# A change to a kernel

A Trainium2 kernel in Tile for eight cores. Each change is traced through the code before it is run; then its result is given, and at the end why.

## The inputs

From the reference program:

~~~python
kernel_name = 'mk_seq_preln_d1_jaxref_r4_7b0c52'
~~~

The reference program's inputs, by name, type and shape, before any split over the cores:

~~~text
L0_attn_x: bfloat16 [2, 2048, 256]
L0_attn_Wq: bfloat16 [256, 256]
L0_attn_Wk: bfloat16 [256, 256]
L0_attn_Wv: bfloat16 [256, 256]
L0_attn_Wb: bfloat16 [256, 4]
L0_attn_conv_q: bfloat16 [256, 1, 4]
L0_attn_conv_k: bfloat16 [256, 1, 4]
L0_attn_conv_v: bfloat16 [256, 1, 4]
L0_attn_g: bfloat16 [64]
L0_attn_Wo: bfloat16 [256, 256]
L0_ffn_centroids: bfloat16 [8, 256]
L0_ffn_routing_bias: bfloat16 [8]
L0_ffn_Wfc_r: bfloat16 [8, 1024, 256]
L0_ffn_Wproj_r: bfloat16 [8, 256, 1024]
L0_ffn_Wfc_sh: bfloat16 [2, 1024, 256]
L0_ffn_Wproj_sh: bfloat16 [2, 256, 1024]
~~~

## The kernel

This version passes the check below. Parts that the changes do not touch are left out, as marked.

~~~python
import numpy as np
import ml_dtypes
import concourse.bass as bass
from concourse import mybir
AF = mybir.ActivationFunctionType
ALU = mybir.AluOpType
AX = mybir.AxisListType
BF = mybir.dt.bfloat16
F32 = mybir.dt.float32
GROUPS = [list(range(8))]
def input_shard_spec():
    c8 = ("core_a", "core_b", "hbm")
    return {
        "L0_ffn_Wfc_r": (c8, None, None),
        "L0_ffn_Wproj_r": (c8, None, None),
        "L0_ffn_Wfc_sh": ("core_a", ("core_b", "hbm"), None),
        "L0_ffn_Wproj_sh": ("core_a", None, ("core_b", "hbm")),
    }
def _consts():
    i = np.arange(128)
    I, J = i[:, None], i[None, :]
    b64 = (I // 64) == (J // 64)
    c = {}
    c["ident"] = np.eye(128)
    c["head"] = b64.astype(float)
    c["ones"] = np.ones((128, 128))
    hi = float(np.float32(ml_dtypes.bfloat16(64e-5)))
    c["he_hi"] = b64 * hi
    c["he_lo"] = b64 * (64e-5 - hi)
    low = ((I // 64) == (J // 64)) & (J < I)
    m8 = ((I // 8) == (J // 8)) & (J < I)
    c["nl8"] = -(m8.astype(float))
    c["nu8"] = -(m8.T.astype(float))
    c["off8t"] = -((low & ((I // 16) == (J // 16)) & ((I // 8) != (J // 8))).T.astype(float))
    c["off16"] = -((low & ((I // 16) != (J // 16))).astype(float))
    c["idm2"] = -2 * np.eye(128)
    c["tri"] = (I < J).astype(float)
    c["sel4"] = np.stack([(i == r) for r in (0, 1, 64, 65)], 1).astype(float)
    c["chunk2"] = np.stack([(i // 64 == r) for r in (0, 1)], 1).astype(float)
    off = {}
    cols = []
    pos = 0
    for k, v in c.items():
        off[k] = (pos, v.shape[1])
        cols.append(v)
        pos += v.shape[1]
    return np.concatenate(cols, 1).astype(ml_dtypes.bfloat16), off
def _percore():
    t = np.zeros((8, 128, 48), np.float32)
    for r in range(8):
        b, s = r // 4, r % 4
        for q in range(8):
            m = 1.0 if (q // 4 == b and q < r) else 0.0
            t[r, :, 16 + q] = m if q else 0.0
            t[r, :, 24 + q] = m
            t[r, :, 32 + q] = (1.0 - m) if q else 0.0
        t[r, :, 8] = 1.0 if s > 0 else 0.0
        t[r, :, 40] = 1.0
        t[r, :, 41] = 1.0 if b == 1 else 0.0
        t[r, :, 42] = -3.0
    return t.reshape(8 * 128, 48)
def kernel(tc, ins, outs):
    nc = tc.nc
    x = ins["L0_attn_x"][:, :, :].flatten_outer_dims()
    cnp, coff = _consts()
    cdram = nc.inline_tensor(cnp, name="kconst")
    pdram = nc.inline_tensor(_percore(), name="kpercore")
    pid = nc.sync.partition_id()
    with (
        tc.sbuf_pool(name="sb", bufs=1) as sb,
        tc.psum_pool(name="ps", bufs=8) as pp,
    ):
        _n = [0]
        TAGS = {"ksq": "s1", "Ysb": "s1", "xn": "s2", "Pk": "s2", "diag": "s3", "lr0": "s3", "qkvT": "s4", "lr1": "s4"}
        KEEP = ("x", "pc", "cst", "x2", "xf", "xfT", "wgt", "acc", "ob", "g_sh", "g_fc0", "g_fc1", "g_pj0", "g_pj1")
        at_cm = tc.sbuf_pool(name="at", bufs=1)
        at = at_cm.__enter__()
        def T(shape, dt=BF, name="t"):
            _n[0] += 1
            return (sb if name in KEEP else at).tile(shape, dt, name=f"{name}_{_n[0]}", tag=TAGS.get(name, f"{name}_{_n[0]}"))
        def P(shape, dt=F32):
            _n[0] += 1
            return pp.tile(shape, dt, name=f"ps_{_n[0]}", tag="b")
        def H(shape, dt=F32):
            _n[0] += 1
            return pp.tile(shape, dt, name=f"ph_{_n[0]}", tag="b")
        E = mybir.EngineType
        ms = tc.manual_schedule(engines={E.PE, E.Activation, E.DVE, E.Pool})
        ms.__enter__()
        wsrc = T([128, 512], BF, "wsrc")
        nc.gpsimd.memset(wsrc[:], 0.0)
        mv = T([128, 5, 2], F32, "mv")
        nc.gpsimd.memset(mv[:], 1.0)
        eps = T([128, 1], F32, "eps")
        nc.gpsimd.memset(eps[:], 1e-5)
        z0 = T([128, 1], F32, "z0")
        nc.gpsimd.memset(z0[:], 0.0)
        x_sb = T([128, 4, 256], BF, "x")
        idt = T([128, 128], BF, "idt")
        cw_b = T([128, 3, 2, 4], BF, "cwb")
        wqkv = T([128, 3, 2, 256], BF, "wqkv")
        xh = T([3, 256], BF, "xh")
        pc = T([128, 48], F32, "pc")
        wb = T([128, 2, 4], BF, "wb")
        cst = T([128, cnp.shape[1]], BF, "cst")
        fs_n = T([128, 2, 256], BF, "fsn")
        ps_n = T([128, 2, 256], BF, "psn")
# ... lines 108 to 110 left out
        g_b = T([128, 1], BF, "gb")
        cent = T([8, 256], BF, "cent")
        rb_b = T([128, 8], BF, "rbb")
        def ld_cw(i, q):
            q.dma_start(out=cw_b[:, i], in_=ins["L0_attn_conv_" + "qkv"[i]][:, :, :].rearrange("(k p) o j -> p k (o j)", p=128))
        def ld_w(i, q):
            q.dma_start(out=wqkv[:, i], in_=ins["L0_attn_W" + "qkv"[i]][:, :].rearrange("(k p) c -> p k c", p=128))
        nc.scalar.dma_start(out=idt[:], in_=cdram[:, 0:128])
        ld_cw(1, nc.scalar)
        ld_w(1, nc.scalar)
        for hf in range(2):
            nc.sync.dma_start(out=x_sb[:, 2 * hf:2 * hf + 2],
                              in_=x[bass.ds(pid * 512 + 256 * hf, 256), :].rearrange("(t p) d -> p t d", p=128))
        nc.sync.dma_start(out=xh[:], in_=x[bass.ds((pid * 512 + 4093) % 4096, 3), :])
        ld_cw(2, nc.gpsimd)
        ld_cw(0, nc.gpsimd)
        ld_w(2, nc.sync)
        nc.sync.dma_start(out=pc[:], in_=pdram[:, :][bass.ds(pid * 128, 128), :])
        ld_w(0, nc.sync)
        nc.sync.dma_start(out=fs_n[:], in_=ins["L0_ffn_Wfc_sh"][0].rearrange("(t p) d -> p t d", p=128))
        nc.sync.dma_start(out=ps_n[:], in_=ins["L0_ffn_Wproj_sh"][0].rearrange("(t p) f -> p t f", p=128))
        nc.sync.dma_start(out=fr_n[:], in_=ins["L0_ffn_Wfc_r"][0].rearrange("(t p) d -> p t d", p=128))
        nc.sync.dma_start(out=cst[:, 128:], in_=cdram[:, 128:])
        nc.sync.dma_start(out=pr_n[:], in_=ins["L0_ffn_Wproj_r"][0].rearrange("(t p) f -> p t f", p=128))
        def C(k):
            o, w = coff[k]
            return cst[:, o:o + w]
        ident = idt[:]
        nc.scalar.preload_act_table_set("natural_log_exp_and_others")
        def warm(n, dep=None):
            wps = P([128, 512])
            for i in range(n):
                nc.tensor.matmul(wps[:], wsrc[:, 0:128], wsrc[:], start=True, stop=True)
        warm(16)
        def cp(eng, out, in_):
            if eng is nc.scalar:
                eng.copy(out, in_)
            else:
                eng.tensor_copy(out, in_)
        I32 = mybir.dt.int32
        def rsqrt(out, xin, n, np_=128, iters=2):
            y = T([128, n], F32, "nr_y")
# ... lines 153 to 155 left out
            V = nc.vector
            V.tensor_scalar(y.bitcast(I32), xin.bitcast(I32), 1, None, ALU.logical_shift_right)
            V.tensor_scalar(y.bitcast(I32), y.bitcast(I32), -1, 0x5F3759DF, ALU.mult, ALU.add)
            V.tensor_scalar(a, xin, -0.5, None, ALU.mult)
            for it in range(iters):
                V.tensor_tensor(t, y, y, ALU.mult)
                V.tensor_tensor(t, t, a, ALU.mult)
                V.scalar_tensor_tensor(out if it == iters - 1 else y, t, 1.5, y, ALU.add, ALU.mult)
        diag = T([128, 3, 2, 4, 128], BF, "diag")
        cw = T([128, 4], F32, "cw")
        nc.gpsimd.tensor_copy(cw[:], cw_b[:, 1, 0])
        for j in range(4):
            nc.scalar.activation(diag[:, 1, 0, j], ident, AF.Copy, scale=cw[:, j:j + 1])
        def diag_pool(i, ct):
            n = len(ct)
            nc.gpsimd.tensor_tensor(diag[:, i, ct[0]:ct[-1] + 1].rearrange("p a b c -> p (a b) c"),
                                    ident.unsqueeze(1).to_broadcast([128, 4 * n, 128]),
                                    cw_b[:, i, ct[0]:ct[-1] + 1].rearrange("p a b -> p (a b)").unsqueeze(2).to_broadcast([128, 4 * n, 128]),
                                    ALU.mult)
        diag_pool(1, (1,))
        diag_pool(2, (0, 1))
        diag_pool(0, (0, 1))
        nc.gpsimd.dma_start(out=wb[:], in_=ins["L0_attn_Wb"][:, :].rearrange("(k p) c -> p k c", p=128))
        nc.gpsimd.dma_start(out=wo_b[:], in_=ins["L0_attn_Wo"][:, :].rearrange("(k p) c -> p k c", p=128))
        for h in range(2):
            nc.gpsimd.dma_start(out=g_b[64 * h:64 * h + 64, :], in_=ins["L0_attn_g"][:].unsqueeze(1))
        nc.gpsimd.dma_start(out=cent[:], in_=ins["L0_ffn_centroids"][:, :])
        nc.gpsimd.dma_start(out=rb_b[:], in_=ins["L0_ffn_routing_bias"][:].partition_broadcast(128))
# ... lines 184 to 210 left out
        s_pj = T([128, 8, 256], BF, "s_pj")
        def w_sh(eng):
            pt = P([128, 2, 256], BF)
            for k in range(2):
                for f in range(2):
                    nc.tensor.transpose(pt[:, k, f * 128:f * 128 + 128], fs_n[:, f, k * 128:k * 128 + 128], ident)
            cp(eng, s_sh[:, 0], pt[:])
            pt = P([128, 2, 256], BF)
            for f in range(2):
                for k in range(2):
                    nc.tensor.transpose(pt[:, f, k * 128:k * 128 + 128], ps_n[:, k, f * 128:f * 128 + 128], ident)
            cp(eng, s_sh[:, 1], pt[:])
        def w_fc(k, eng):
            for h in range(2):
                pt = P([128, 4, 128], BF)
                for f in range(4):
                    nc.tensor.transpose(pt[:, f], fr_n[:, 4 * h + f, k * 128:k * 128 + 128], ident)
                cp(eng, s_fc[:, k, h * 512:h * 512 + 512], pt[:].rearrange("p f c -> p (f c)"))
        def w_pj(h, eng):
            pt = P([128, 2, 256], BF)
            for f in range(2):
                for k in range(2):
                    nc.tensor.transpose(pt[:, f, k * 128:k * 128 + 128], pr_n[:, k, (2 * h + f) * 128:(2 * h + f) * 128 + 128], ident)
            cp(eng, s_pj[:, 2 * h:2 * h + 2], pt[:])
        g_sh = T([128, 8, 1024], BF, "g_sh")
        g_fc = [T([128, 8, 1024], BF, "g_fc%d" % k) for k in range(2)]
        g_pj = [T([128, 8, 1024], BF, "g_pj%d" % k) for k in range(2)]
        bc_list = [(g_sh, s_sh[:].rearrange("p a b c -> p (a b c)")),
                   (g_fc[0], s_fc[:, 0]), (g_fc[1], s_fc[:, 1]),
                   (g_pj[0], s_pj[:, 0:4].rearrange("p a b -> p (a b)")),
                   (g_pj[1], s_pj[:, 4:8].rearrange("p a b -> p (a b)"))]
        def gather(dst, src):
            with tc.collective(replica_groups=GROUPS, shared_outs=[dst[:]], sems=1) as cc:
                (recv,) = cc.sems
                inc = cc.remote_dma_broadcast_einops(dst[:], src, remote_sem=recv, repeat="R p f -> S p R f")
                cc.wait_inc(recv, 16, acquire=[dst[:]])
# ... lines 247 to 277 left out
        beta = T([128, 16], F32, "beta")
        def h64(ap):
            return ap.rearrange("p t (h d) -> p (t h) d", h=4)
        def bc(ap, n):
            return ap.unsqueeze(2).to_broadcast([128, n, 64])
        def conv_tok(i, hf, dst):
            pk = P([128, 2, 256])
            for t2 in range(2):
                t = 2 * hf + t2
                for ct in range(2):
                    for j in range(4):
                        nc.tensor.matmul(pk[:, t2, ct * 128:ct * 128 + 128],
                                         qkvT[:, i, ct, t * 128 + j + 1:t * 128 + j + 129], diag[:, i, ct, j],
                                         start=(j == 0), stop=(j == 3))
            nc.scalar.activation(dst[:, 2 * hf:2 * hf + 2], pk[:], AF.Silu)
        for hf in (1, 0):
# ... lines 294 to 304 left out
        for hf in range(2):
# ... lines 306 to 327 left out
        gather(*bc_list[1])
        def H2():
            return H([128, 2, 128])
        def sq(name):
            return [T([128, 2, 128], BF, name + str(s)) for s in range(2)]
        L8, L8T, G, o8T, o16 = sq("L8"), sq("L8T"), sq("G"), sq("o8T"), sq("o16")
        AA = []
# ... lines 335 to 362 left out
        for s in range(2):
            nc.gpsimd.tensor_tensor(o16[s][:], AA[s][1][:], M2(C("off16")), ALU.mult)
        def mm(out, terms):
            for t in range(2):
                for n, (l, r) in enumerate(terms):
                    lt = l[:, t] if len(l.shape) == 3 else l
                    rt = r[:, t] if len(r.shape) == 3 else r
                    nc.tensor.matmul(out[:, t], lt, rt, start=(n == 0), stop=(n == len(terms) - 1))
        def stage(d1, t1, d2=None, t2=None):
            for s in range(2):
                p1 = H2()
# ... lines 374 to 389 left out
        Y, Q4T = sq("Y"), sq("Q4T")
        stage(Q4T, lambda s: [(P2[s][:], P2T[s][:]), (ident, ident)], Y, lambda s: [(P2T[s][:], G[s][:]), (ident, G[s][:])])
        X, XT = sq("X8"), sq("X8T")
        stage(X, lambda s: [(Q4T[s][:], Y[s][:])], XT, lambda s: [(Y[s][:], Q4T[s][:])])
        g32 = T([128, 1], F32, "g32")
        nc.vector.tensor_copy(g32[:], g_b[:])
        rb = T([128, 8], F32, "rb")
        nc.vector.tensor_copy(rb[:], rb_b[:])
        wo = T([128, 2, 256], BF, "wo")
        nc.vector.tensor_scalar(wo[:], wo_b[:], g32[:, 0:1], None, ALU.mult)
        Pm = sq("Pm")
        stage(Pm, lambda s: [(o8T[s][:], X[s][:])])
        D, DT = sq("D"), sq("DT")
        stage(DT, lambda s: [(Pm[s][:], XT[s][:]), (ident, XT[s][:])], D, lambda s: [(XT[s][:], Pm[s][:]), (ident, X[s][:])])
        N, NT = sq("N"), sq("NT")
        stage(N, lambda s: [(DT[s][:], o16[s][:])], NT, lambda s: [(o16[s][:], DT[s][:])])
        Q2T, Y2 = sq("Q2T"), sq("Y2")
        stage(Q2T, lambda s: [(N[s][:], NT[s][:]), (ident, ident)], Y2, lambda s: [(NT[s][:], D[s][:]), (ident, D[s][:])])
        Xf = sq("Xf")
        for s in range(2):
            p1 = H2()
            mm(p1, [(Q2T[s][:], Y2[s][:])])
            (nc.scalar.mul(Xf[s][:], p1[:], 3.0) if s == 0 else nc.vector.tensor_scalar(Xf[s][:], p1[:], 3.0, None, ALU.mult))
        Ysb = T([128, 4, 256], BF, "Ysb")
        Pk = T([128, 4, 256], BF, "Pk")
        Pv = T([128, 4, 256], BF, "Pv")
        pco = H([128, 2, 2, 8])
        pys = []
        for t in range(4):
            py = H([128, 256])
            nc.tensor.matmul(py[:], Xf[t // 2][:, t % 2], kn[:, t], start=True, stop=False)
            nc.tensor.matmul(py[:], C("idm2"), kn[:, t], start=False, stop=True)
            pys.append(py)
        for t in range(4):
            nc.scalar.copy(Ysb[:, t], pys[t][:])
            pv_eng = nc.gpsimd if t < 2 else nc.vector
            nc.vector.tensor_tensor(Pk[:, t], Ysb[:, t], kb[:, t], ALU.mult)
            pv_eng.tensor_tensor(Pv[:, t], Ysb[:, t], vb[:, t], ALU.mult)
        tc.keep_in_program_order(nc.scalar.preload_act_table_set("natural_log_exp_and_others"))
        for t in range(4):
            for ab, src in ((0, Pk), (1, Pv)):
                for ct in range(2):
                    nc.tensor.matmul(pco[:, ab, ct, 2 * t:2 * t + 2], src[:, t, ct * 128:ct * 128 + 128], C("chunk2"),
                                     start=True, stop=True)
        ca = T([128, 2, 8], F32, "ca")
        cb = T([128, 2, 8], F32, "cb")
        cAB = T([128, 2, 2, 9], F32, "cAB")
        cA, cB = cAB[:, 0], cAB[:, 1]
        zer = T([128, 8], F32, "zer")
        nc.gpsimd.memset(zer[:], 0.0)
        nc.gpsimd.memset(cA[:, :, 0:1], 1.0)
        nc.gpsimd.memset(cB[:, :, 0:1], 0.0)
        nc.vector.tensor_scalar(ca[:], pco[:, 0], -1.0, 1.0, ALU.mult, ALU.add)
        nc.vector.tensor_copy(cb[:], pco[:, 1])
        for ct in range(2):
            nc.vector.tensor_tensor_scan(cA[:, ct, 1:9], ca[:, ct], zer[:], 1.0, ALU.mult, ALU.add)
        for ct in range(2):
            nc.vector.tensor_tensor_scan(cB[:, ct, 1:9], ca[:, ct], cb[:, ct], 0.0, ALU.mult, ALU.add)
        exd = T([128, 8, 4], F32, "exd")
        with tc.collective(replica_groups=GROUPS, shared_outs=[exd[:]], sems=1) as cc:
            (recv,) = cc.sems
            inc = cc.remote_dma_broadcast_einops(exd[:], cAB[:].rearrange("p a c n -> p (a c) n")[:, :, 8], remote_sem=recv,
                                                 repeat="R p f -> S p R f")
            cc.wait_inc(recv, 16, acquire=[exd[:]])
        def spec(ap):
            return ap.rearrange("p k (n c) -> p k n c", c=64)[:, :, :, 0:2]
        pqs = H([128, 2, 16])
        for ct in range(2):
            nc.tensor.matmul(pqs[:, ct].rearrange("p (n c) -> p n c", c=2), C("head"),
                             qe[:, ct].rearrange("p (n c) -> p n c", c=64)[:, :, 0:2], start=True, stop=True)
        rqf = rq[:].rearrange("p k n c -> p (k n c)")
        nc.scalar.activation(rqf, pqs[:].rearrange("p k n -> p (k n)"), AF.Ln, bias=z0[:, 0:1], scale=1.0)
        nc.scalar.activation(rqf, rqf, AF.Exp, scale=-0.5)
        pvs = H([128, 2, 16])
        for ct in range(2):
            for t in range(4):
                nc.tensor.matmul(pvs[:, ct, 4 * t:4 * t + 4], vb[:, t, ct * 128:ct * 128 + 128], C("sel4"), start=True, stop=True)
        qn = T([128, 2, 8, 2], F32, "qn")
        nc.vector.tensor_tensor(qn[:], spec(qT[:]), rq[:], ALU.mult)
# ... lines 469 to 472 left out
        for ct in range(2):
            nc.tensor.matmul(pal[:], C("ones"), sp[:, ct].rearrange("p n c -> p (n c)"), start=(ct == 0), stop=(ct == 1))
        wu = T([128, 2, 2, 8, 2], F32, "wu")
        nc.vector.tensor_copy(wu[:, 0], spec(kbT[:]))
        nc.vector.tensor_copy(wu[:, 1], pvs[:].rearrange("p k (n c) -> p k n c", c=2))
        nc.vector.memset(spec(qe[:]), 1.0 / 64)
        al = T([128, 8, 3], F32, "al")
        nc.vector.tensor_tensor(al[:], pal[:].rearrange("p (n c) -> p n c", c=3), pc[:, 40:43].unsqueeze(1).to_broadcast([128, 8, 3]), ALU.mult)
        w4 = wu[:].rearrange("p i k n c -> p (i k) n c")
        tmp8 = T([128, 4, 8], F32, "tmp8")
        nc.vector.tensor_tensor(tmp8[:], w4[:, :, :, 0], al[:, :, 2].unsqueeze(1).to_broadcast([128, 4, 8]), ALU.mult)
        nc.vector.tensor_tensor(w4[:, :, :, 1], w4[:, :, :, 1], tmp8[:], ALU.add)
        for i in range(2):
            nc.vector.tensor_tensor(wu[:, i], wu[:, i], al[:, :, 0:2].unsqueeze(1).to_broadcast([128, 2, 8, 2]), ALU.mult)
        adds = wu[:, 1]
        nc.vector.tensor_tensor(spec(qT[:]), qn[:], wu[:, 0], ALU.subtract)
        w_fc(1, nc.scalar)
        gather(*bc_list[2])
        w_pj(0, nc.scalar)
        w_pj(1, nc.scalar)
        gather(*bc_list[3])
        w_pj(2, nc.scalar)
        w_pj(3, nc.scalar)
        gather(*bc_list[4])
        ev = exd[:].rearrange("p r (a c) -> p a c r", a=2)
        fAB = T([128, 2, 2, 8], F32, "fAB")
        for a in range(2):
            nc.vector.tensor_tensor(fAB[:, a], ev[:, a], pc[:, 16 + 8 * a:24 + 8 * a].unsqueeze(1).to_broadcast([128, 2, 8]), ALU.mult)
        nc.vector.tensor_tensor(fAB[:, 0], fAB[:, 0], pc[:, 32:40].unsqueeze(1).to_broadcast([128, 2, 8]), ALU.add)
        sS = T([128, 2, 8], F32, "sS")
        Sd = T([128, 2, 8], F32, "Sd")
        nc.vector.tensor_tensor_scan(sS[:].rearrange("p c r -> p (c r)"), fAB[:, 0].rearrange("p c r -> p (c r)"),
                                     fAB[:, 1].rearrange("p c r -> p (c r)"), 0.0, ALU.mult, ALU.add)
        for ct in range(2):
            nc.vector.scalar_tensor_tensor(Sd[:, ct], cA[:, ct, 0:8], sS[:, ct, 7:8], cB[:, ct, 0:8], ALU.mult, ALU.add)
        ou = [T([128, 2, 256], BF, "ou%d" % i) for i in range(2)]
        osq = [T([128, 2, 256], BF, "osq%d" % i) for i in range(2)]
        oh = [T([128, 2, 256], BF, "oh%d" % i) for i in range(2)]
        lr = [T([128, 2, 256], F32, "lr%d" % i) for i in range(2)]
        lb = [T([128, 2, 256], BF, "lb%d" % i) for i in range(2)]
        x2p = []
        st2 = T([128, 4, 6], F32, "st2")
        mv2 = T([128, 4, 2], F32, "mv2")
        ve2 = T([128, 4], F32, "ve2")
        rs2 = T([128, 4], F32, "rs2")
        for hf in range(2):
            n4 = slice(4 * hf, 4 * hf + 4)
            nc.vector.tensor_tensor(ou[hf][:].rearrange("p k (n c) -> p k n c", c=64),
                                    qT[:, :, 256 * hf:256 * hf + 256].rearrange("p k (n c) -> p k n c", c=64),
                                    Sd[:, :, n4].unsqueeze(3).to_broadcast([128, 2, 4, 64]), ALU.mult)
            so = ou[hf][:].rearrange("p k (n c) -> p k n c", c=64)[:, :, :, 0:2]
            nc.vector.tensor_tensor(so, so, adds[:, :, n4], ALU.add)
            nc.vector.tensor_tensor(osq[hf][:], ou[hf][:], ou[hf][:], ALU.mult)
        for hf in range(2):
            pss = P([128, 2, 256])
            nc.tensor.matmul(pss[:], C("he_hi"), qe[:, :, 256 * hf:256 * hf + 256], start=True, stop=False)
            nc.tensor.matmul(pss[:], C("he_lo"), qe[:, :, 256 * hf:256 * hf + 256], start=False, stop=False)
            nc.tensor.matmul(pss[:], C("head"), osq[hf][:], start=False, stop=True)
            nc.scalar.activation(lr[hf][:], pss[:], AF.Ln, bias=z0[:, 0:1], scale=1.0 / 64)
            nc.scalar.activation(lb[hf][:], lr[hf][:], AF.Exp, scale=-0.5)
            nc.vector.tensor_tensor(oh[hf][:], ou[hf][:], lb[hf][:], ALU.mult)
        for hf in range(2):
            pw = P([128, 2, 256])
            x2p.append(pw)
            for t2 in range(2):
                t = 2 * hf + t2
                nc.tensor.matmul(pw[:, t2], ident, x_sb[:, t], start=True, stop=False)
                for ct in range(2):
                    nc.tensor.matmul(pw[:, t2], oh[hf][:, ct, t2 * 128:t2 * 128 + 128], wo[:, ct], start=False, stop=(ct == 1))
            h2 = slice(2 * hf, 2 * hf + 2)
            for t in (2 * hf, 2 * hf + 1):
                nc.vector.bn_stats(st2[:, t], pw[:, t % 2])
                nc.vector.bn_aggr(mv2[:, t], st2[:, t])
            nc.scalar.activation(rs2[:, h2], mv2[:, h2, 1], AF.Ln, bias=eps[:, 0:1])
            nc.scalar.activation(rs2[:, h2], rs2[:, h2], AF.Exp, scale=-0.5)
        tc.keep_in_program_order(nc.scalar.preload_act_table_set("gelu_and_others"))
        xf = T([128, 4, 256], F32, "xf")
        xfb = T([128, 4, 256], BF, "xfb")
        xfl = T([128, 4, 256], BF, "xfl")
        xfT = T([128, 2, 512], BF, "xfT")
        xlT = T([128, 2, 512], BF, "xlT")
        pts = [H([128, 2, 128], BF) for t in range(4)]
        def xfb_t(t):
            nc.vector.tensor_scalar(xfb[:, t], x2p[t // 2][:, t % 2], mv2[:, t, 0:1], rs2[:, t:t + 1], ALU.subtract, ALU.mult)
            for k in range(2):
                nc.tensor.transpose(pts[t][:, k], xfb[:, t, k * 128:k * 128 + 128], ident)
        def xfT_t(t):
            nc.vector.tensor_copy(xfT[:, :, 128 * t:128 * t + 128], pts[t][:])
        xfb_t(0)
        xfb_t(1)
        xfT_t(0)
        xfb_t(2)
        xfT_t(1)
        xfb_t(3)
        xfT_t(2)
        xfT_t(3)
        acc = T([128, 4, 256], F32, "acc")
        for t in range(4):
            nc.vector.tensor_scalar(xf[:, t], x2p[t // 2][:, t % 2], mv2[:, t, 0:1], rs2[:, t:t + 1], ALU.subtract, ALU.mult)
            nc.gpsimd.tensor_tensor(xfl[:, t], xf[:, t], xfb[:, t], ALU.subtract)
        for hf in range(2):
            nc.vector.tensor_tensor(acc[:, 2 * hf:2 * hf + 2], x2p[hf][:], xf[:, 2 * hf:2 * hf + 2], ALU.add)
        for t in range(4):
            pt = H([128, 2, 128], BF)
            for k in range(2):
                nc.tensor.transpose(pt[:, k], xfl[:, t, k * 128:k * 128 + 128], ident)
            nc.vector.tensor_copy(xlT[:, :, 128 * t:128 * t + 128], pt[:])
        ms.__exit__(None, None, None)
        cT = T([128, 2, 8], BF, "cT")
        pt = H([128, 2, 8], BF)
        for k in range(2):
            nc.tensor.transpose(pt[:, k], cent[:, k * 128:k * 128 + 128], ident[0:8, 0:8])
        nc.vector.tensor_copy(cT[:], pt[:])
        pr = H([128, 4, 8])
        for t in range(4):
            for n, (a, k) in enumerate(((xfT, 0), (xfT, 1), (xlT, 0), (xlT, 1))):
                nc.tensor.matmul(pr[:, t], a[:, k, t * 128:t * 128 + 128], cT[:, k], start=(n == 0), stop=(n == 3))
        raw = T([128, 4, 8], F32, "raw")
        nc.vector.tensor_copy(raw[:], pr[:])
        bal = T([128, 4, 8], F32, "bal")
        nc.vector.tensor_tensor(bal[:], raw[:], rb[:].unsqueeze(1).to_broadcast([128, 4, 8]), ALU.add)
        mx = T([128, 4, 8], F32, "mx")
        for t in range(4):
            nc.vector.max(mx[:, t], bal[:, t])
        sel = T([128, 4, 8], F32, "sel")
        nc.vector.tensor_tensor(sel[:], bal[:], mx[:, :, 1:2].to_broadcast([128, 4, 8]), ALU.is_ge)
        sg = T([128, 4, 8], F32, "sg")
        nc.scalar.activation(sg[:], raw[:], AF.Tanh, scale=0.5)
        nc.vector.tensor_scalar(sg[:], sg[:], 0.5, 0.5, ALU.mult, ALU.add)
        sm = T([128, 4, 8], F32, "sm")
        nc.vector.tensor_tensor(sm[:], sg[:], sel[:], ALU.mult)
        smx = T([128, 4], F32, "smx")
        nc.vector.reduce_max(smx[:], sm[:], axis=AX.X)
        nc.vector.tensor_tensor(sm[:], sg[:], smx[:].unsqueeze(2).to_broadcast([128, 4, 8]), ALU.subtract)
        nc.scalar.activation(sm[:], sm[:], AF.Exp)
        nc.vector.tensor_tensor(sm[:], sm[:], sel[:], ALU.mult)
        ssum = T([128, 4], F32, "ssum")
        nc.vector.reduce_sum(ssum[:], sm[:], axis=AX.X)
        nc.vector.reciprocal(ssum[:], ssum[:])
        wgt = T([128, 4, 8], F32, "wgt")
        nc.vector.tensor_tensor(wgt[:], sm[:], ssum[:].unsqueeze(2).to_broadcast([128, 4, 8]), ALU.mult)
        at_cm.__exit__(None, None, None)
        wk_cm = tc.sbuf_pool(name="wk", bufs=2, reuse_waits="tile")
        wk = wk_cm.__enter__()
        def fc_w(e, k, f):
            if e < 8:
                return g_fc[k][:, e, f * 128:f * 128 + 128]
            r = (e - 8) * 4 + f // 2
            return g_sh[:, r, k * 256 + (f % 2) * 128:k * 256 + (f % 2) * 128 + 128]
        def pj_w(e, f):
            if e < 8:
                return g_pj[f // 4][:, e, (f % 4) * 256:(f % 4) * 256 + 256]
            r = (e - 8) * 4 + f // 2
            return g_sh[:, r, 512 + (f % 2) * 256:512 + (f % 2) * 256 + 256]
        for e in (8, 9, 0, 1, 2, 3, 4, 5, 6, 7):
            h = wk.tile([128, 8, 512], BF, name="h", tag="h")
            for f in range(8):
                p1 = P([128, 512])
                for k in range(2):
                    nc.tensor.matmul(p1[:], fc_w(e, k, f), xfT[:, k], start=(k == 0), stop=(k == 1))
                nc.scalar.activation(h[:, f], p1[:], AF.Gelu)
            for t in range(4):
                p2 = P([128, 256])
                for f in range(8):
                    nc.tensor.matmul(p2[:], h[:, f, t * 128:t * 128 + 128], pj_w(e, f), start=(f == 0), stop=(f == 7))
                if e >= 8:
                    nc.vector.tensor_tensor(acc[:, t], p2[:], acc[:, t], ALU.add)
                else:
                    nc.vector.scalar_tensor_tensor(acc[:, t], p2[:], wgt[:, t, e:e + 1], acc[:, t], ALU.mult, ALU.add)
        ob = T([128, 4, 256], BF, "ob")
        nc.vector.tensor_copy(ob[:], acc[:])
        of = wk.tile([128, 8, 1024], BF, name="of", tag="of", bufs=1)
        with tc.collective(replica_groups=GROUPS, shared_outs=[of[:]], sems=1) as cc:
            (recv,) = cc.sems
            cc.remote_dma_broadcast_einops(of[:], ob[:].rearrange("p t d -> p (t d)"), remote_sem=recv, repeat="R p f -> S p R f")
            cc.wait_inc(recv, 16, acquire=[of[:]])
        ofl = outs[0][:, :, :].flatten_outer_dims().rearrange("(r t p) d -> p r t d", r=8, p=128)
        nc.sync.dma_start(out=ofl, in_=of[:].rearrange("p r (t d) -> p r t d", t=4))
        wk_cm.__exit__(None, None, None)
~~~

## The check

Each version is built for the chip and then run in the instruction-level simulator with its race detector on. The run must end, and the outputs must be finite and agree with the reference within bounds. A version can fail by a data race, a semaphore race, a deadlock, NaN or inf, wrong values, a read of memory that it has not written, or a refusal by the build. The simulator fills memory that was never written with NaN and refuses most reads of bytes that still belong to an earlier tile. Tile gives a tile its slot at its first write; tiles of one tag take their slots in the order in which the code first writes them, while other ready work may be reordered; a deadlock over slots is found when the kernel is built.

## Change 1, to the kernel above

~~~diff
--- before.py
+++ after.py
@@ -35,6 +35,9 @@
     c["off16"] = -((low & ((I // 16) != (J // 16))).astype(float))
     c["idm2"] = -2 * np.eye(128)
     c["tri"] = (I < J).astype(float)
+    c["iota1"] = np.tile(np.arange(1, 129), (128, 1))
+    c["iota129"] = np.tile(np.arange(129, 257), (128, 1))
+    c["io8"] = np.tile(np.arange(8), (128, 4))
     c["sel4"] = np.stack([(i == r) for r in (0, 1, 64, 65)], 1).astype(float)
     c["chunk2"] = np.stack([(i // 64 == r) for r in (0, 1)], 1).astype(float)
     off = {}
@@ -72,7 +75,7 @@
     ):
         _n = [0]
         TAGS = {"ksq": "s1", "Ysb": "s1", "xn": "s2", "Pk": "s2", "diag": "s3", "lr0": "s3", "qkvT": "s4", "lr1": "s4"}
-        KEEP = ("x", "pc", "cst", "x2", "xf", "xfT", "wgt", "acc", "ob", "g_sh", "g_fc0", "g_fc1", "g_pj0", "g_pj1")
+        KEEP = ("x", "pc", "cst", "idt", "xf", "xfb", "xfT", "cent", "rb", "mv2", "rs2", "s_pj", "ob", "acc", "g_sh", "g_fc0", "g_fc1", "g_pj0", "g_pj1")
         at_cm = tc.sbuf_pool(name="at", bufs=1)
         at = at_cm.__enter__()
         def T(shape, dt=BF, name="t"):
@@ -493,7 +496,6 @@
         gather(*bc_list[3])
         w_pj(2, nc.scalar)
         w_pj(3, nc.scalar)
-        gather(*bc_list[4])
         ev = exd[:].rearrange("p r (a c) -> p a c r", a=2)
         fAB = T([128, 2, 2, 8], F32, "fAB")
         for a in range(2):
@@ -548,9 +550,7 @@
         tc.keep_in_program_order(nc.scalar.preload_act_table_set("gelu_and_others"))
         xf = T([128, 4, 256], F32, "xf")
         xfb = T([128, 4, 256], BF, "xfb")
-        xfl = T([128, 4, 256], BF, "xfl")
         xfT = T([128, 2, 512], BF, "xfT")
-        xlT = T([128, 2, 512], BF, "xlT")
         pts = [H([128, 2, 128], BF) for t in range(4)]
         def xfb_t(t):
             nc.vector.tensor_scalar(xfb[:, t], x2p[t // 2][:, t % 2], mv2[:, t, 0:1], rs2[:, t:t + 1], ALU.subtract, ALU.mult)
@@ -566,54 +566,12 @@
         xfb_t(3)
         xfT_t(2)
         xfT_t(3)
-        acc = T([128, 4, 256], F32, "acc")
-        for t in range(4):
-            nc.vector.tensor_scalar(xf[:, t], x2p[t // 2][:, t % 2], mv2[:, t, 0:1], rs2[:, t:t + 1], ALU.subtract, ALU.mult)
-            nc.gpsimd.tensor_tensor(xfl[:, t], xf[:, t], xfb[:, t], ALU.subtract)
-        for hf in range(2):
-            nc.vector.tensor_tensor(acc[:, 2 * hf:2 * hf + 2], x2p[hf][:], xf[:, 2 * hf:2 * hf + 2], ALU.add)
-        for t in range(4):
-            pt = H([128, 2, 128], BF)
-            for k in range(2):
-                nc.tensor.transpose(pt[:, k], xfl[:, t, k * 128:k * 128 + 128], ident)
-            nc.vector.tensor_copy(xlT[:, :, 128 * t:128 * t + 128], pt[:])
-        ms.__exit__(None, None, None)
-        cT = T([128, 2, 8], BF, "cT")
-        pt = H([128, 2, 8], BF)
-        for k in range(2):
-            nc.tensor.transpose(pt[:, k], cent[:, k * 128:k * 128 + 128], ident[0:8, 0:8])
-        nc.vector.tensor_copy(cT[:], pt[:])
-        pr = H([128, 4, 8])
-        for t in range(4):
-            for n, (a, k) in enumerate(((xfT, 0), (xfT, 1), (xlT, 0), (xlT, 1))):
-                nc.tensor.matmul(pr[:, t], a[:, k, t * 128:t * 128 + 128], cT[:, k], start=(n == 0), stop=(n == 3))
-        raw = T([128, 4, 8], F32, "raw")
-        nc.vector.tensor_copy(raw[:], pr[:])
-        bal = T([128, 4, 8], F32, "bal")
-        nc.vector.tensor_tensor(bal[:], raw[:], rb[:].unsqueeze(1).to_broadcast([128, 4, 8]), ALU.add)
-        mx = T([128, 4, 8], F32, "mx")
-        for t in range(4):
-            nc.vector.max(mx[:, t], bal[:, t])
-        sel = T([128, 4, 8], F32, "sel")
-        nc.vector.tensor_tensor(sel[:], bal[:], mx[:, :, 1:2].to_broadcast([128, 4, 8]), ALU.is_ge)
-        sg = T([128, 4, 8], F32, "sg")
-        nc.scalar.activation(sg[:], raw[:], AF.Tanh, scale=0.5)
-        nc.vector.tensor_scalar(sg[:], sg[:], 0.5, 0.5, ALU.mult, ALU.add)
-        sm = T([128, 4, 8], F32, "sm")
-        nc.vector.tensor_tensor(sm[:], sg[:], sel[:], ALU.mult)
-        smx = T([128, 4], F32, "smx")
-        nc.vector.reduce_max(smx[:], sm[:], axis=AX.X)
-        nc.vector.tensor_tensor(sm[:], sg[:], smx[:].unsqueeze(2).to_broadcast([128, 4, 8]), ALU.subtract)
-        nc.scalar.activation(sm[:], sm[:], AF.Exp)
-        nc.vector.tensor_tensor(sm[:], sm[:], sel[:], ALU.mult)
-        ssum = T([128, 4], F32, "ssum")
-        nc.vector.reduce_sum(ssum[:], sm[:], axis=AX.X)
-        nc.vector.reciprocal(ssum[:], ssum[:])
-        wgt = T([128, 4, 8], F32, "wgt")
-        nc.vector.tensor_tensor(wgt[:], sm[:], ssum[:].unsqueeze(2).to_broadcast([128, 4, 8]), ALU.mult)
         at_cm.__exit__(None, None, None)
-        wk_cm = tc.sbuf_pool(name="wk", bufs=2, reuse_waits="tile")
+        wk_cm = tc.sbuf_pool(name="wk", bufs=1, reuse_waits="tile")
         wk = wk_cm.__enter__()
+        def W(shape, dt=BF, name="w", tag=None):
+            _n[0] += 1
+            return wk.tile(shape, dt, name=f"{name}_{_n[0]}", tag=tag or f"{name}_{_n[0]}")
         def fc_w(e, k, f):
             if e < 8:
                 return g_fc[k][:, e, f * 128:f * 128 + 128]
@@ -624,24 +582,231 @@
                 return g_pj[f // 4][:, e, (f % 4) * 256:(f % 4) * 256 + 256]
             r = (e - 8) * 4 + f // 2
             return g_sh[:, r, 512 + (f % 2) * 256:512 + (f % 2) * 256 + 256]
-        for e in (8, 9, 0, 1, 2, 3, 4, 5, 6, 7):
-            h = wk.tile([128, 8, 512], BF, name="h", tag="h")
+        io8 = C("io8").rearrange("p (t e) -> p t e", t=4)
+        hs = [W([128, 8, 512], BF, "hs%d" % i) for i in range(2)]
+        def fc1_sh(i):
             for f in range(8):
                 p1 = P([128, 512])
                 for k in range(2):
-                    nc.tensor.matmul(p1[:], fc_w(e, k, f), xfT[:, k], start=(k == 0), stop=(k == 1))
-                nc.scalar.activation(h[:, f], p1[:], AF.Gelu)
+                    nc.tensor.matmul(p1[:], fc_w(8 + i, k, f), xfT[:, k], start=(k == 0), stop=(k == 1))
+                nc.scalar.activation(hs[i][:, f], p1[:], AF.Gelu)
+        ya = []
+        def fc2_sh(i, ts):
+            for t in ts:
+                if i == 0 and t % 2 == 0:
+                    ya.append(P([128, 2, 256]))
+                for f in range(8):
+                    nc.tensor.matmul(ya[t // 2][:, t % 2], hs[i][:, f, t * 128:t * 128 + 128], pj_w(8 + i, f),
+                                     start=(i == 0 and t % 2 == 0 and f == 0), stop=False)
+        V = nc.vector
+        xfl = W([128, 4, 256], BF, "xfl")
+        xlT = W([128, 2, 512], BF, "xlT")
+        cT = W([128, 2, 8], BF, "cT")
+        for t in range(4):
+            V.tensor_scalar(xf[:, t], x2p[t // 2][:, t % 2], mv2[:, t, 0:1], rs2[:, t:t + 1], ALU.subtract, ALU.mult)
+            V.tensor_tensor(xfl[:, t], xf[:, t], xfb[:, t], ALU.subtract)
+        acc = T([128, 4, 256], F32, "acc")
+        for hf in range(2):
+            V.tensor_tensor(acc[:, 2 * hf:2 * hf + 2], x2p[hf][:], xf[:, 2 * hf:2 * hf + 2], ALU.add)
+        fc1_sh(0)
+        pc8 = H([128, 2, 8], BF)
+        for k in range(2):
+            nc.tensor.transpose(pc8[:, k], cent[:, k * 128:k * 128 + 128], ident[0:8, 0:8])
+        V.tensor_copy(cT[:], pc8[:])
+        for t in range(4):
+            pt = H([128, 2, 128], BF)
+            for k in range(2):
+                nc.tensor.transpose(pt[:, k], xfl[:, t, k * 128:k * 128 + 128], ident)
+            V.tensor_copy(xlT[:, :, 128 * t:128 * t + 128], pt[:])
+        pr = H([128, 4, 8])
+        for t in range(4):
+            for n, (a, k) in enumerate(((xfT, 0), (xfT, 1), (xlT, 0), (xlT, 1))):
+                nc.tensor.matmul(pr[:, t], a[:, k, t * 128:t * 128 + 128], cT[:, k], start=(n == 0), stop=(n == 3))
+        raw = W([128, 4, 8], F32, "raw")
+        bal = W([128, 4, 8], F32, "bal")
+        mx = W([128, 4, 8], F32, "mx")
+        mi = W([128, 4, 8], mybir.dt.uint32, "mi")
+        V.tensor_tensor(bal[:], pr[:], rb[:].unsqueeze(1).to_broadcast([128, 4, 8]), ALU.add)
+        V.tensor_copy(raw[:], pr[:])
+        for t in range(4):
+            V.max(mx[:, t], bal[:, t])
+        for t in range(4):
+            V.max_index(mi[:, t], mx[:, t], bal[:, t])
+        oh2 = W([128, 2, 4, 8], F32, "oh2")
+        for j in range(2):
+            V.tensor_tensor(oh2[:, j], io8, mi[:, :, j:j + 1].to_broadcast([128, 4, 8]), ALU.is_equal)
+        sel = W([128, 4, 8], BF, "sel")
+        V.tensor_tensor(sel[:], oh2[:, 0], oh2[:, 1], ALU.add)
+        fc1_sh(1)
+        pk = H([128, 6, 8])
+        for t in range(4):
+            nc.tensor.matmul(pk[:, t], C("tri"), sel[:, t], start=True, stop=(t % 2 == 0))
+            if t % 2:
+                nc.tensor.matmul(pk[:, t], C("ones"), sel[:, t - 1], start=False, stop=True)
+        for hf in range(2):
+            for t2 in range(2):
+                nc.tensor.matmul(pk[:, 4 + hf], C("ones"), sel[:, 2 * hf + t2], start=(t2 == 0), stop=(t2 == 1))
+        rank = W([128, 4, 8], F32, "rank")
+        V.scalar_tensor_tensor(rank[:], pk[:, 0:4], 1.0, sel[:], ALU.add, ALU.mult)
+        cntf = W([1, 2, 8], F32, "cntf")
+        cmax = W([1, 8], F32, "cmax")
+        reg = W([1, 16], mybir.dt.int32, "reg")
+        V.tensor_copy(cntf[:], pk[0:1, 4:6])
+        V.tensor_tensor(cmax[:], cntf[:, 0], cntf[:, 1], ALU.max)
+        V.tensor_scalar(reg[:, 0:8], cmax[:], 128.0, 1.0, ALU.min, ALU.max)
+        V.reduce_max(reg[:, 8:9], cmax[:], axis=AX.X)
+        S1 = [W([128, 8, 128], BF, "S%d" % t) for t in range(4)]
+        SW = [W([128, 8, 128], BF, "SW%d" % t) for t in range(4)]
+        def onehot(out, t, io):
+            V.tensor_tensor(out, io.unsqueeze(1).to_broadcast([128, 8, 128]),
+                            rank[:, t].unsqueeze(2).to_broadcast([128, 8, 128]), ALU.is_equal)
+        onehot(S1[0][:], 0, C("iota1"))
+        onehot(S1[1][:], 1, C("iota1"))
+        ohr = W([128, 2, 4, 8], F32, "ohr")
+        sg = W([128, 2, 4], F32, "sg")
+        w2 = W([128, 2, 4], F32, "w2")
+        V.tensor_tensor(ohr[:], oh2[:], raw[:].unsqueeze(1).to_broadcast([128, 2, 4, 8]), ALU.mult)
+        V.reduce_sum(sg[:].rearrange("p j t -> p (j t)"), ohr[:].rearrange("p j t e -> p (j t) e"), axis=AX.X)
+        nc.scalar.activation(sg[:], sg[:], AF.Tanh, scale=0.5)
+        V.tensor_tensor(w2[:, 0], sg[:, 0], sg[:, 1], ALU.subtract)
+        nc.scalar.activation(w2[:, 0], w2[:, 0], AF.Tanh, scale=0.25)
+        V.tensor_scalar(w2[:, 1], w2[:, 0], -0.5, 0.5, ALU.mult, ALU.add)
+        V.tensor_scalar(w2[:, 0], w2[:, 0], 0.5, 0.5, ALU.mult, ALU.add)
+        V.tensor_tensor(ohr[:], oh2[:], w2[:].unsqueeze(3).to_broadcast([128, 2, 4, 8]), ALU.mult)
+        wt = W([128, 4, 8], F32, "wt")
+        V.tensor_tensor(wt[:], ohr[:, 0], ohr[:, 1], ALU.add)
+        def weigh(t):
+            nc.gpsimd.tensor_tensor(SW[t][:], S1[t][:], wt[:, t].unsqueeze(2).to_broadcast([128, 8, 128]), ALU.mult)
+        weigh(0)
+        weigh(1)
+        onehot(S1[2][:], 2, C("iota1"))
+        onehot(S1[3][:], 3, C("iota1"))
+        weigh(2)
+        weigh(3)
+        gather(*bc_list[4])
+        fc2_sh(0, range(4))
+        _, ns = nc.values_load_multi_w_load_instructions(reg[0:1, 0:8], engines=[E.PE, E.DVE, E.Activation],
+                                                         min_val=1, max_val=128)
+        RR = []
+        for eng, m in ((nc.tensor, 2), (nc.scalar, 4), (nc.vector, 4)):
+            rs_ = [eng.shape_register(i) for i in range(8)]
+            for g in range(2):
+                eng.move_shape(rs_[4 * g:4 * g + 4], [[(1, ns[4 * g + i]), (128, m)] for i in range(4)])
+            RR.append(rs_)
+        RP, RA, RV = RR
+        yT = [W([128, 4, 128], BF, "yT%d" % i) for i in range(2)]
+        for i in range(2):
+            nc.gpsimd.memset(yT[i][:], 0.0)
+        xgs, hes, Ps, ys, pys = {}, {}, {}, {}, {}
+        def fl(ap):
+            return ap.rearrange("p a b c -> p (a b) c")
+        def ex_gather(e, S):
+            pg = P([128, 2, 2, 128])
+            for hf in range(2):
+                for k in range(2):
+                    for t2 in range(2):
+                        t = 2 * hf + t2
+                        nc.tensor.matmul(pg[:, k, hf], xfb[:, t, k * 128:k * 128 + 128], S[t][:, e],
+                                         start=(t2 == 0), stop=(t2 == 1))
+            xgs[e] = W([128, 2, 2, 128], BF, "xg", tag="xg%d" % (e % 3))
+            nc.scalar.activation(fl(xgs[e][:]).shape_from_register(RA[e]), fl(pg[:]).shape_from_register(RA[e]), AF.Copy)
+        def ex_fc1(e):
+            hes[e] = W([128, 8, 2, 128], BF, "he", tag="he%d" % (e % 2))
+            for f2 in range(4):
+                p1 = P([128, 2, 2, 128])
+                for f in range(2):
+                    for k in range(2):
+                        nc.tensor.matmul(p1[:, f].shape_from_register(RP[e]), fc_w(e, k, 2 * f2 + f),
+                                         xgs[e][:, k].shape_from_register(RP[e]), start=(k == 0), stop=(k == 1))
+                nc.scalar.activation(fl(hes[e][:, 2 * f2:2 * f2 + 2]).shape_from_register(RA[e]),
+                                     fl(p1[:]).shape_from_register(RA[e]), AF.Gelu)
+        def ex_fc2(e):
+            p2 = P([128, 2, 2, 128])
+            for k in range(2):
+                for f in range(8):
+                    nc.tensor.matmul(p2[:, k].shape_from_register(RP[e]), pj_w(e, f)[:, k * 128:k * 128 + 128],
+                                     hes[e][:, f].shape_from_register(RP[e]), start=(f == 0), stop=(f == 7))
+            V.tensor_copy(yT[e % 2][:].shape_from_register(RV[e]), fl(p2[:]).shape_from_register(RV[e]))
+        def ex_P(e, S):
+            pp_ = P([128, 4, 128], BF)
             for t in range(4):
-                p2 = P([128, 256])
-                for f in range(8):
-                    nc.tensor.matmul(p2[:], h[:, f, t * 128:t * 128 + 128], pj_w(e, f), start=(f == 0), stop=(f == 7))
-                if e >= 8:
-                    nc.vector.tensor_tensor(acc[:, t], p2[:], acc[:, t], ALU.add)
-                else:
-                    nc.vector.scalar_tensor_tensor(acc[:, t], p2[:], wgt[:, t, e:e + 1], acc[:, t], ALU.mult, ALU.add)
+                nc.tensor.transpose(pp_[:, t], S[t][:, e], ident)
+            Ps[e] = W([128, 4, 128], BF, "P", tag="P%d" % (e % 4))
+            V.tensor_copy(Ps[e][:], pp_[:])
+        def ex_ytr(e):
+            py = P([128, 2, 256], BF)
+            for hf in range(2):
+                for k in range(2):
+                    nc.tensor.transpose(py[:, hf, k * 128:k * 128 + 128], yT[e % 2][:, 2 * k + hf], ident)
+            ys[e] = W([128, 2, 256], BF, "y", tag="y%d" % (e % 2))
+            nc.scalar.copy(ys[e][:], py[:])
+        def ex_scatter(e):
+            for t in range(4):
+                nc.tensor.matmul(ya[t // 2][:, t % 2], Ps[e][:, t], ys[e][:, t // 2], start=False, stop=(e == 7 and t % 2 == 1))
+        fc2_sh(1, range(0, 2))
+        ex_gather(0, S1)
+        ex_gather(1, S1)
+        fc2_sh(1, range(2, 4))
+        for e in range(10):
+            if 2 <= e:
+                ex_ytr(e - 2)
+            if e < 8:
+                ex_fc1(e)
+                ex_P(e, SW)
+            if 2 <= e:
+                ex_scatter(e - 2)
+            if 1 <= e <= 8:
+                ex_fc2(e - 1)
+            if e + 2 < 8:
+                ex_gather(e + 2, S1)
+        big = nc.values_load(reg[0:1, 8:9], min_val=0, max_val=256)
+        with tc.If(big > 128):
+            for t in range(4):
+                onehot(S1[t][:], t, C("iota129"))
+                V.tensor_tensor(SW[t][:], S1[t][:], wt[:, t].unsqueeze(2).to_broadcast([128, 8, 128]), ALU.mult)
+            yx = [P([128, 2, 256]) for hf in range(2)]
+            pf = [P([128, 2, 2, 128]) for i in range(2)]
+            pb16 = P([128, 512], BF)
+            xg = W([128, 2, 2, 128], BF, "xg", tag="xg0")
+            he = W([128, 8, 2, 128], BF, "he", tag="he0")
+            Pe = W([128, 4, 128], BF, "P", tag="P0")
+            ye = W([128, 2, 256], BF, "y", tag="y0")
+            for e in range(8):
+                for hf in range(2):
+                    for k in range(2):
+                        for t2 in range(2):
+                            t = 2 * hf + t2
+                            nc.tensor.matmul(pf[0][:, k, hf], xfb[:, t, k * 128:k * 128 + 128], S1[t][:, e],
+                                             start=(t2 == 0), stop=(t2 == 1))
+                V.tensor_copy(xg[:], pf[0][:])
+                for f2 in range(4):
+                    p1 = pf[(f2 + 1) % 2]
+                    for f in range(2):
+                        for k in range(2):
+                            nc.tensor.matmul(p1[:, f], fc_w(e, k, 2 * f2 + f), xg[:, k], start=(k == 0), stop=(k == 1))
+                    nc.scalar.activation(he[:, 2 * f2:2 * f2 + 2], p1[:], AF.Gelu)
+                for k in range(2):
+                    for f in range(8):
+                        nc.tensor.matmul(pf[1][:, k], pj_w(e, f)[:, k * 128:k * 128 + 128], he[:, f], start=(f == 0), stop=(f == 7))
+                V.tensor_copy(yT[0][:], fl(pf[1][:]))
+                for t in range(4):
+                    nc.tensor.transpose(pb16[:, 128 * t:128 * t + 128], SW[t][:, e], ident)
+                V.tensor_copy(Pe[:].rearrange("p a b -> p (a b)"), pb16[:])
+                for hf in range(2):
+                    for k in range(2):
+                        c = hf * 256 + k * 128
+                        nc.tensor.transpose(pb16[:, c:c + 128], yT[0][:, 2 * k + hf], ident)
+                V.tensor_copy(ye[:].rearrange("p a b -> p (a b)"), pb16[:])
+                for t in range(4):
+                    nc.tensor.matmul(yx[t // 2][:, t % 2], Pe[:, t], ye[:, t // 2], start=(e == 0 and t % 2 == 0),
+                                     stop=(e == 7 and t % 2 == 1))
+            for hf in range(2):
+                V.tensor_tensor(acc[:, 2 * hf:2 * hf + 2], yx[hf][:], acc[:, 2 * hf:2 * hf + 2], ALU.add)
         ob = T([128, 4, 256], BF, "ob")
-        nc.vector.tensor_copy(ob[:], acc[:])
-        of = wk.tile([128, 8, 1024], BF, name="of", tag="of", bufs=1)
+        for hf in range(2):
+            V.tensor_tensor(ob[:, 2 * hf:2 * hf + 2], ya[hf][:], acc[:, 2 * hf:2 * hf + 2], ALU.add)
+        ms.__exit__(None, None, None)
+        of = W([128, 8, 1024], BF, "of")
         with tc.collective(replica_groups=GROUPS, shared_outs=[of[:]], sems=1) as cc:
             (recv,) = cc.sems
             cc.remote_dma_broadcast_einops(of[:], ob[:].rearrange("p t d -> p (t d)"), remote_sem=recv, repeat="R p f -> S p R f")
~~~

### Trace

1. Hunks in order.
- `_consts` gains `iota1`, `iota129` (128 columns each) and `io8` (32 columns), so `cst` widens.
- `KEEP` moves `idt`, `xfb`, `cent`, `rb`, `mv2`, `rs2`, `s_pj` into pool `sb`, and drops `wgt` and `x2`.
- `gather(*bc_list[4])` moves to after the `at` pool closes.
- `xfl`, `xlT`, `acc` and the router move past `at_cm.__exit__`; `ms.__exit__` moves to after `ob`.
- `wk` becomes `bufs=1` with helper `W`.
- Dense experts become routed ones: `mi`, `oh2`, `sel`, `rank`, `reg`, one-hots `S1`/`SW`, shape registers, tags `xg0-2`, `he0-1`, `P0-3`, `y0-1`, accumulators `ya`, and a `tc.If(big > 128)` branch with `yx`, `pf`, `pb16`.
- `ob` becomes `ya + acc`, and `of` comes from `W`.

2. Constants. bf16 holds integers to 256 exactly, so 129..256 survive the cast. `io8` is `np.tile(np.arange(8), (128, 4))`, shape [128, 32], viewed as t=4 by e=8. All three lie past column 128, which `cst[:, 128:]` loads. The offsets in `coff` are computed from the same dictionary, so `sel4` and `chunk2` shift consistently.

3. Does anything read an `at` tile after that pool closes? Reads after it: `x2p` (PSUM), `mv2`, `rs2`, `xf`, `xfb`, `xfT`, `cent`, `idt`, `rb`, `cst`, the `g_*` tiles, and `s_pj` through the moved gather. Every SBUF name is in `KEEP`. `rb_b`, `wo`, `z0`, `eps` and `exd` have only earlier printed uses. `wgt` is no longer made or read. No stale read arises here.

4. Space. `sb` per partition: g tiles 81920, `xf` and `acc` 8192, `s_pj` 4096, `x`, `xfb`, `xfT`, `ob` 8192, `cst` 1702*2 = 3404, small ones about 1040; near 104 KiB. `wk`: `hs` 16384, `S1`+`SW` 16384, `of` 16384, `he` 8192, `P` 4096, `xg` 3072, `xfl`+`xlT` 4096, `yT` 2048, `y` 2048, small ones about 1600; near 73 KiB. That is about 177 KiB against roughly 208. The `at` phase loses `xfl` and `xlT` (4096 bytes) and gains 576 in `cst`; it does not grow.

5. Routing values. `V.max` gives eight sorted values and `V.max_index` their positions; columns 0 and 1 are used. `oh2[:, j]` compares `io8` with `mi`, both small integers exact in fp32. `sel` is 0 or 1. `tri` is I<J, so as lhsT it yields the exclusive prefix; odd `t` adds `ones` times `sel[t-1]`. `rank = (pk+1)*sel` is 1-based within a 256-token half, 0 when unselected, which no iota matches. The `scalar_tensor_tensor` has one PSUM input, `pk`; `sel` is in SBUF, as the Trainium skill's PSUM page requires.

6. Weights. Old: softmax of two sigmoids. New: with T the tanh of raw/2, the sigmoid difference is 0.5(T1-T2), and sigmoid of it is 0.5+0.5*tanh(0.25(T1-T2)). The code uses `scale=0.25` on `sg0-sg1`. These agree. Rounding the weights to bf16 in `SW` adds under half a percent per element.

7. `pk` bank. Six regions share one bank. Each group closes before the next `start=True`: t=1 starts with `tri`, then `ones` accumulates, then t=2 starts. Clearing bits leaves finished data intact, so the earlier regions hold.

8. Does `ya` lose its first half or accumulate stale data? For i=0, t=0, f=0 `start=True` clears the bank's bits. f=1..7 accumulate. t=1, f=0 has `start=False` on columns 256..511, whose bits are clear, so it overwrites. This is the page's idiom of `first_mm` only on the first matmul of that bank with disjoint columns. i=1 and all scatters use `start=False`. No other tile shares the bank while `ya` lives. The even half never sees `stop=True`; the page says `last_mm` behaves as 0x0. The last write for each bank has `stop` set (e==7, odd t).

9. PSUM slots under the fixed order. `ya` holds two of eight from `fc2_sh(0)` on. `x2p` holds two until the `acc` adds, which stand on the vector queue, before `fc1_sh(0)` in the code, and need only earlier work. In trip e: `py` (read by scalar), four `p1` (scalar), `pp_` (vector), `p2` (vector), `pg` (scalar). Each reader follows its writer in program order and waits on nothing later. Even with every slot filled, the oldest transient can drain. In the branch: `ya` 2, `yx` 2, `pf` 2, `pb16` 1 = 7. It fits.

10. SBUF tags, by trip. Trip 0: `fc1(0)`, `P0`, `gather(2)` into `xg2`. Trip 1: `fc1(1)` into `he1`, `fc2(0)` reads `he0`, `gather(3)` takes `xg0`, last read by `fc1(0)`. Trip 2: `ytr(0)`, `fc1(2)` takes `he0`, already read by `fc2(0)`. Trip 4: `P0` is rewritten for e=4; `scatter(0)` read it in trip 2. `y0` is rewritten for e=2 in trip 4, after `scatter(0)`. `yT[0]`: `fc2(0)` writes in trip 1, `ytr(0)` reads in trip 2, `fc2(2)` writes in trip 3. Trip 9 runs `ytr(7)` and `scatter(7)` only. No wait points forward.

11. Register shapes. `ns[e]` is the larger half count clamped to 1..128. ACT and DVE use (1,n),(128,4) on `fl` views with four blocks; PE uses (128,2) on `[128, 2, 128]` views. `xg`, `p1`, `he` and `p2` are written and read over exactly these columns. Could unwritten bytes escape? Only `yT` is read whole, by `ex_ytr`; `nc.gpsimd.memset(yT[i][:], 0.0)` fills it, and later leftovers are finite. Slots beyond the half's count meet all-zero columns of `SW`, so they contribute 0. The shape-register calls themselves are not described by the Trainium skill.

12. Index layout. `pg[:, k, hf]` is [feature, slot]; `p2[:, k]` is [feature, hf, slot]; `yT[2*k+hf]` matches the flattened order; `py[:, hf, k*128..]` becomes [slot, feature]. `Ps[e][:, t]` is [slot, token], multiplying `ys[e][:, t // 2]`. The result lands on tokens in half t//2, as required.

13. Moved gather. `s_pj` is complete from `w_pj(0..3)`, and `g_pj1` is first read by `pj_w(e, f)` with f>=4 for e<8, after the gather in program order. `fc2_sh` uses `g_sh` only. `gather(*bc_list[0])` is not printed; nothing here moved it. No core's send waits for another's later work.

14. GpSimd operands: `weigh` uses `S1`, `SW`, `wt`, and the memsets use `yT`; all SBUF. `xfl` moved to vector.

15. The branch. `big` is the greatest count, written by `reduce_max` to an int32 cell, within 0..256. When taken, ranks 129..256 are processed into `yx`, with the same single-start idiom per bank, and added to `acc`. When skipped, nothing after reads what it wrote: only `acc`, already complete, and `ya`. `pf[0]`, `pf[1]` alternate with a reader between reuses, which Tile orders.

16. Weighing. No fault was found in slots, coverage, bits or indices. The riskiest new access is the whole read of `yT` behind register-shaped writes, closed by the memset and zero `SW` columns. What remains is the builder's handling of shape registers and of the branch inside the manual schedule, which the printed lines do not contradict. The forecast is a pass.

Verdict before the run: it passes the check (chance of passing: 75 in 100).

### Result

The version passed the check.

## Why change 1 passed

A near version deadlocked:

~~~text
concourse.bass_interp.DeadlockException: Deadlock detected!
Tile ps_368_1898 (needed by I-1887, BassTileConditionalBlock from kernel.py::763) is waiting for a slot of tag 'b' of pool 'ps' (bufs=8); only 2 of that tag's slots are held (by ps_266_1110, ps_267_1127), but this control-flow block can't start until as many are free as its body uses.
If the tiles on a line above must be live at the same time, raise bufs= for their tag or give some of them another tag.
Core 0, ins I-2477, InstTensorTensor from kernel.py::808 deadlocked waiting for instruction I-2474, InstTensorTensor from kernel.py::805 to complete in instruction I-2477
[cut]
~~~

From that version to this one:

~~~diff
--- before.py
+++ after.py
@@ -766,37 +766,36 @@
                 V.tensor_tensor(SW[t][:], S1[t][:], wt[:, t].unsqueeze(2).to_broadcast([128, 8, 128]), ALU.mult)
             yx = [P([128, 2, 256]) for hf in range(2)]
+            pf = [P([128, 2, 2, 128]) for i in range(2)]
+            pb16 = P([128, 512], BF)
+            xg = W([128, 2, 2, 128], BF, "xg", tag="xg0")
+            he = W([128, 8, 2, 128], BF, "he", tag="he0")
+            Pe = W([128, 4, 128], BF, "P", tag="P0")
+            ye = W([128, 2, 256], BF, "y", tag="y0")
             for e in range(8):
-                pg = P([128, 2, 2, 128])
                 for hf in range(2):
                     for k in range(2):
                         for t2 in range(2):
                             t = 2 * hf + t2
-                            nc.tensor.matmul(pg[:, k, hf], xfb[:, t, k * 128:k * 128 + 128], S1[t][:, e],
+                            nc.tensor.matmul(pf[0][:, k, hf], xfb[:, t, k * 128:k * 128 + 128], S1[t][:, e],
                                              start=(t2 == 0), stop=(t2 == 1))
-                xg = W([128, 2, 2, 128], BF, "xg", tag="xg0")
-                V.tensor_copy(xg[:], pg[:])
-                he = W([128, 8, 2, 128], BF, "he", tag="he0")
+                V.tensor_copy(xg[:], pf[0][:])
                 for f2 in range(4):
-                    p1 = P([128, 2, 2, 128])
+                    p1 = pf[(f2 + 1) % 2]
                     for f in range(2):
                         for k in range(2):
                             nc.tensor.matmul(p1[:, f], fc_w(e, k, 2 * f2 + f), xg[:, k], start=(k == 0), stop=(k == 1))
                     nc.scalar.activation(he[:, 2 * f2:2 * f2 + 2], p1[:], AF.Gelu)
-                p2 = P([128, 2, 2, 128])
                 for k in range(2):
                     for f in range(8):
-                        nc.tensor.matmul(p2[:, k], pj_w(e, f)[:, k * 128:k * 128 + 128], he[:, f], start=(f == 0), stop=(f == 7))
-                V.tensor_copy(yT[0][:], fl(p2[:]))
-                pp_ = P([128, 4, 128], BF)
+                        nc.tensor.matmul(pf[1][:, k], pj_w(e, f)[:, k * 128:k * 128 + 128], he[:, f], start=(f == 0), stop=(f == 7))
+                V.tensor_copy(yT[0][:], fl(pf[1][:]))
                 for t in range(4):
-                    nc.tensor.transpose(pp_[:, t], SW[t][:, e], ident)
-                Pe = W([128, 4, 128], BF, "P", tag="P0")
-                V.tensor_copy(Pe[:], pp_[:])
-                py = P([128, 2, 256], BF)
+                    nc.tensor.transpose(pb16[:, 128 * t:128 * t + 128], SW[t][:, e], ident)
+                V.tensor_copy(Pe[:].rearrange("p a b -> p (a b)"), pb16[:])
                 for hf in range(2):
                     for k in range(2):
-                        nc.tensor.transpose(py[:, hf, k * 128:k * 128 + 128], yT[0][:, 2 * k + hf], ident)
-                ye = W([128, 2, 256], BF, "y", tag="y0")
-                V.tensor_copy(ye[:], py[:])
+                        c = hf * 256 + k * 128
+                        nc.tensor.transpose(pb16[:, c:c + 128], yT[0][:, 2 * k + hf], ident)
+                V.tensor_copy(ye[:].rearrange("p a b -> p (a b)"), pb16[:])
                 for t in range(4):
                     nc.tensor.matmul(yx[t // 2][:, t % 2], Pe[:, t], ye[:, t // 2], start=(e == 0 and t % 2 == 0),
~~~

The easiest place to break is PSUM at `with tc.If(big > 128):`. Tag "b" has `bufs=8`. The two `ya` tiles are still live at the branch, because `ob` reads `ya[hf][:]` after it, so six slots are free.

The message states the deciding rule: a control-flow block "can't start until as many are free as its body uses". Slots that rotate inside the body therefore do not help here, where two of the eight are held across the block.

The passing body writes five "b" tiles: two in `yx`, two from `pf = [P([128, 2, 2, 128]) for i in range(2)]`, and `pb16`. With `ya` that makes seven of eight.

The near version called `P` inside `for e in range(8)`: `pg`, four `p1`, `p2`, `pp_` and `py`, eight per trip. With `yx` that is 66 allocations. How the builder counts that demand is not printed; by the message it exceeded the six free slots. The two held tiles, ps_266_1110 and ps_267_1127, are likely `ya`.

The wait of I-2477 on I-2474 is likely a consequence of the block never starting. Reuse of `pf` and `pb16` stays safe because each is read out before its next write, and Tile orders those accesses. A deadlock found at build gives no program.

On a chip. No chip run of this version is shown, and a pass in the simulator leaves that open.

The trace in hindsight. The forecast was right. Step 9 decided it: "`ya` 2, `yx` 2, `pf` 2, `pb16` 1 = 7. It fits." Step 15 closed the reuse of `pf[0]` and `pf[1]`. Step 9 did not say that the block needs its slots free before it starts, and step 16 named `yT` rather than the branch as the riskiest place. The recounts agree: 1702 columns, 3404 bytes, seven banks. The pass settles for the simulator the doubt in steps 11 and 16 about the builder accepting shape registers and the branch. Whether the test inputs took the branch is not shown. Step 13 rested on a gather of `bc_list[0]` that is not printed.

To carry over. When a change adds a Tile `If` block whose body allocates from a slotted pool, for each tag add the tiles held across the block to the further slots its body uses and compare with that tag's `bufs`; allocating once before an inner loop, instead of on every trip, keeps that demand small.
